# A change to a kernel

A Trainium2 kernel in raw Bass. Each change is traced through the code before it is run; then its result is given, and at the end why.

## The inputs

From the reference program:

~~~python
kernel_name = 'mk_decoder_preln_d2_seqx_r4_e046d4'
~~~

The reference program's inputs, by name, type and shape:

~~~text
x: float32 [4, 512, 512]
ctx_1024: float32 [4, 512, 256]
L0_attn_wq: float32 [2048, 512]
L0_attn_wk: float32 [512, 512]
L0_attn_wv: float32 [512, 512]
L0_attn_wo: float32 [512, 2048]
L0_xattn_Wq: float32 [128, 256]
L0_xattn_bq: float32 [128]
L0_xattn_Wk: float32 [128, 256]
L0_xattn_bk: float32 [128]
L0_ffn_lut: float32 [16]
L0_ffn_gate_idx: int32 [1376, 512]
L0_ffn_up_idx: int32 [1376, 512]
L0_ffn_down_idx: int32 [512, 1376]
L1_attn_W_attn: float32 [512, 1536]
L1_attn_W_proj: float32 [512, 512]
L1_attn_lambda_q1: float32 [512]
L1_attn_lambda_k1: float32 [512]
L1_attn_lambda_q2: float32 [512]
L1_attn_lambda_k2: float32 [512]
L1_xattn_in_proj_w: float32 [512, 256]
L1_xattn_conv_w: float32 [512, 4]
L1_xattn_conv_b: float32 [512]
L1_xattn_x_proj_w: float32 [48, 512]
L1_xattn_dt_proj_w: float32 [512, 16]
L1_xattn_dt_proj_b: float32 [512]
L1_xattn_A_log: float32 [512, 16]
L1_xattn_D: float32 [512]
L1_ffn_factors: float32 [8, 512, 512]
L1_ffn_bias: float32 [512]
~~~

## The kernel

This version passes the check below. Parts that the changes do not touch are left out, as marked.

~~~python
import math
from contextlib import ExitStack
import numpy as np
import concourse.bass as bass
from concourse import mybir
ALU = mybir.AluOpType
ACT = mybir.ActivationFunctionType
AX_X = mybir.AxisListType.X
F32 = mybir.dt.float32
F32R = mybir.dt.float32r
BF16 = mybir.dt.bfloat16
I32 = mybir.dt.int32
P = 128
B, T, D = 4, 512, 512
TT = T // P
KD = D // P
# ... lines 17 to 19 left out
HEADS, KV, HD = 16, 4, 128
REPS = HEADS // KV
# ... lines 22 to 24 left out
INTER = 1376
OT = -(-INTER // P)
LUT = 16
DH, DHD = 16, 16
LAMBDA_INIT = 0.8 - 0.6 * math.exp(-0.3 * 0)
DI, DS, DC, DR = 512, 16, 4, 16
ET = DI // P
# ... lines 32 to 38 stand in the diff
class Ring:
    def __init__(self, full, free, steps, last_steps=None):
        self.full, self.free = full, free
        self.place, self.per = self.deal(steps)
        self.last_place = self.place if last_steps is None else self.deal(last_steps)[0]
    def deal(self, steps):
        per, place = [0] * len(self.full), {}
        for n, step in enumerate(steps):
            b = n % len(self.full)
            assert step not in place, step
            place[step] = (b, per[b])
            per[b] += 1
        return place, per
# ... lines 52 to 56 left out
    def wait_free(self, eng, i, out=None, consumed=()):
# ... lines 58 to 64 left out
        for b, count in need.items():
            eng.wait_ge(self.free[b], i * self.per[b] + count + 1)
class Core:
    def __init__(self, nc):
        self.nc, self.taken = nc, []
    def sem(self, name):
        self.taken.append(self.nc.alloc_semaphore(name=name))
        return self.taken[-1]
    def sems(self, name, n):
        return [self.sem(f"{name}{k}") for k in range(n)]
# ... lines 75 to 78 left out
class Consts:
    def __init__(self, sb):
        self.ident = sb("ident", [P, P], F32)
# ... lines 82 to 88 stand in the diff
        self.waited = core.sem(f"{tag}_ln_waited")
        self.var_ready = core.sem(f"{tag}_ln_var")
# ... lines 91 to 96 left out
        self.xn = sb(f"{tag}_xn", [P, TT, D], F32)
def start_at_one(eng, *sems):
    for sem in sems:
        eng.sem_inc(sem, 1)
def wait_apart(eng, sem, value, waited):
    eng.wait_ge(sem, value)
    eng.sem_inc(waited, 1)
# ... lines 104 to 107 left out
def norm_stats(nc, dve, norm, x, i):
    for tt in range(TT):
        last = nc.vector.bn_stats(norm.stats[:, tt, :], x[:, i, tt, :])
    last.then_inc(norm.stats_done, 1)
    wait_apart(dve, norm.stats_done, i * 2 + 1, norm.waited)
    for tt in range(TT):
        last = nc.vector.bn_aggr(norm.mean_var[:, tt, :], norm.stats[:, tt, :])
    last.then_inc(norm.stats_done, 1)
# ... lines 116 to 120 left out
    for tt in range(TT):
# ... lines 122 to 131 left out
def norm_tensor(nc, pe, norm, ident, ring, banks, i, in_pass=None, tiles=range(KD)):
    pe.wait_ge(norm.xn_ready, (i + 1) * TT)
    for k in tiles:
        b, turn = ring.at(("xn", k), i if in_pass is None else in_pass)
        pe.wait_ge(ring.free[b], turn)
        for tt in range(TT):
# ... lines 138 to 140 left out
def stage_setup(core, sb, dram, x, consts):
# ... lines 142 to 144 left out
    with nc.Block() as block:
# ... lines 146 to 152 left out
        def _(dve):
            nc.vector.memset(consts.minus_half[:], -0.5)
            nc.vector.memset(consts.ones[:], 1.0)
            dve.wait_ge(loaded, 16 * 3)
            nc.vector.tensor_copy(consts.ident_bf[:], consts.ident[:])
            nc.vector.tensor_copy(consts.mask_bf[:], mask_f[:])
# ... lines 159 to 192 stand in the diff
            if n:
# ... lines 194 to 207 stand in the diff
        dve, mask, picks, s = self.nc.vector, self.mask, self.picks, n % 2
        dve.wait_ge(self.idx_in[s], (i * (self.PER_PASS // 2) + n // 2 + 1) * 16)
        self.own_step(i, n, 0)
# ... lines 211 to 223 stand in the diff
        for level in range(3):
# ... lines 225 to 231 stand in the diff
    nc = core.nc
    scale = 1.0 / math.sqrt(HD)
    wq = sb("a_wq", [P, KD, HEADS * HD], F32)
    wk = sb("a_wk", [P, KD, KV * HD], F32)
    wv = sb("a_wv", [P, KD, KV * HD], F32)
    wo = sb("a_wo", [P, HEADS, D], F32)
# ... lines 238 to 240 left out
    xn_t = sb("a_xn_t", [P, KD, T], F32)
# ... lines 242 to 252 left out
    banks = [psum(f"a_bank{b}", [P, 512], F32) for b in range(4)]
# ... lines 254 to 269 left out
    ring = Ring(core.sems("a_full", 4), core.sems("a_free", 4), steps(True), steps(False))
    first = Ring(core.sems("a_first_full", 4), core.sems("a_first_free", 4), xn_steps + proj(0) + v_steps)
    lookup = Lookup(core, sb, dram, scratch)
    w_in = {n: core.sem(f"a_in_{n}") for n in ("wk", "wv", "wo", "rope")}
    wq_in = core.sems("a_in_wq", KV)
    x_in = core.sem("a_in_x")
    swapped = core.sems("a_swapped", 2)
    by_sin = core.sem("a_by_sin")
    rope_done = core.sems("a_rope_done", 2)
    score_full = core.sems("a_score_full", 2)
    max_done = core.sem("a_max_done")
    neg_ready = core.sem("a_neg_ready")
    exp_done = core.sems("a_exp_done", 2)
# ... lines 283 to 289 left out
    def load_queries(eng, g):
        columns = slice(g * REPS * HD, (g + 1) * REPS * HD)
        eng.dma_start(wq[:, :, columns], dram["wq_t"].rearrange("(k p) o -> p k o", p=P)[:, :, columns]) \
            .then_inc(wq_in[g], 16)
    with nc.Block() as block:
        @block.sync
        def _(sp):
            sp.dma_start(wk[:], dram["wk_t"].rearrange("(k p) o -> p k o", p=P)).then_inc(w_in["wk"], 16)
            sp.dma_start(cos2[:], dram["cos2"]).then_inc(w_in["rope"], 16)
            sp.dma_start(sin2[:], dram["sin2"]).then_inc(w_in["rope"], 16)
            load_queries(sp, 0)
            sp.dma_start(wv[:], dram["wv_t"].rearrange("(k p) o -> p k o", p=P)).then_inc(w_in["wv"], 16)
# ... lines 302 to 306 left out
        def _(pe):
# ... lines 308 to 319 left out
            def scores(i, g, heads):
                for r in heads:
# ... lines 322 to 328 left out
                    for tt in range(TT):
# ... lines 330 to 332 left out
                        lo = P if tt == 0 else 0
# ... lines 334 to 337 left out
            def turn_probs(i, g, tt, prev):
                b, turn = ring.at(("turn", g, tt, prev), i)
                pe.wait_ge(ring.free[b], turn)
                lo = 0 if prev else P
# ... lines 342 to 362 left out
            def one_pass(i, more):
                for g in range(KV):
# ... lines 365 to 385 left out
                    pe.wait_ge(w_in["wo"], 16)
# ... lines 387 to 398 left out
            pe.wait_ge(w_in["wk"], 16)
            project(first, 0, 0, proj(0))
            pe.wait_ge(w_in["wv"], 16)
# ... lines 402 to 405 left out
        def _(act):
            def take(step, i, out, ring=ring):
                b, turn = ring.at(step, i)
                act.wait_ge(ring.full[b], turn)
                nc.scalar.copy(out, banks[b][:]).then_inc(ring.free[b], 1)
# ... lines 411 to 419 left out
            def swap(ring, in_pass, i, g, steps):
                for step in steps:
# ... lines 422 to 427 left out
                    nc.scalar.copy(rope_b[h:P, n % 2, :], banks[b][0:h, :]).then_inc(swapped[n % 2], 1)
            def features(ring, i):
                for k in (1, 3):
                    take(("xn", k), i, xn_t[:, k, :], ring)
# ... lines 432 to 434 left out
            def one_pass(i, more):
                for g in range(KV):
                    if g == KV - 1 and more:
                        features(ring, i)
# ... lines 439 to 443 left out
                    exponentials(i, g, (2,))
# ... lines 445 to 450 stand in the diff
                    for tt in range(TT):
                        take(("pv", g, tt), i, out_t[:, tt, :])
# ... lines 453 to 458 stand in the diff
            swap(first, 0, 0, 0, proj(0)[0:2])
            load_queries(act, 1)
            act.dma_start(wo[:], dram["wo_t"].rearrange("(h p) o -> p h o", p=P)).then_inc(w_in["wo"], 16)
# ... lines 462 to 469 left out
        def _(dve):
# ... lines 471 to 490 left out
            def features(ring, i):
                for k in (0, 2):
                    take(("xn", k), i, xn_t[:, k, :], ring)
# ... lines 494 to 534 left out
            dve.wait_ge(w_in["rope"], 32)
# ... lines 536 to 540 left out
        def _(pool):
# ... lines 542 to 558 left out
            def one_pass(i, more):
                for g in range(KV):
# ... lines 561 to 569 left out
                    probabilities(i, h + 3)
# ... lines 571 to 576 stand in the diff
            passes(pool, one_pass)
def stage_context(core, sb, psum, dram, x, consts, scratch):
    nc = core.nc
    ctx_t = sb("b_ctx_t", [P, B, KC, T], F32)
    w_in = core.sem("b_in_w")
    w_rest_in = core.sem("b_in_w_rest")
    stored = core.sem("b_stored")
    STORES = 4 * 16
# ... lines 585 to 590 left out
    xn_t = sb("b_xn_t", [P, KD, T], F32)
# ... lines 592 to 600 left out
    banks = [psum(f"b_bank{b}", [P, 512], F32) for b in range(NB)]
    xn_steps = [("xn", k) for k in range(KD)]
    turn_steps = [("turn", n) for n in range(TT)]
    ring = Ring(core.sems("b_full", NB), core.sems("b_free", NB),
# ... lines 605 to 626 left out
    m_ring = Ring(core.sems("m_full", 4), core.sems("m_free", 4),
# ... lines 628 to 641 left out
    factor_in = core.sems("r_factor_in", 2)
    factor_added = core.sem("r_factor_added")
    PER_PASS = RANK // B
    assert PER_PASS == 2
    with nc.Block() as block:
# ... lines 647 to 777 left out
        def _(dve):
            def add(i, tts):
                for tt in tts:
                    b, turn = ring.at(("out", tt), i)
                    dve.wait_ge(ring.full[b], turn)
                    nc.vector.tensor_tensor(x[:, i, tt, :], banks[b][:], x[:, i, tt, :], ALU.add) \
                        .then_inc(ring.free[b], 1)
# ... lines 785 to 787 left out
            def one_pass(i, more):
# ... lines 789 to 801 left out
                for tap in range(DC):
# ... lines 803 to 814 left out
                    if tap == 0:
                        for k in (0, 2):
                            b, turn = ring.at(("xn", k), i)
                            dve.wait_ge(ring.full[b], turn)
                            nc.vector.tensor_copy(xn_t[:, k, :], banks[b][:]).then_inc(ring.free[b], 1)
                b, turn = m_ring.at(("dbl",), i)
                dve.wait_ge(m_ring.full[b], turn)
                dve.wait_ge(stored, i * STORES + 1)
                nc.vector.tensor_copy(dbl[:], m_banks[b][0:DR + 2 * DS, :]).then_inc(m_ring.free[b], 1)
# ... lines 824 to 837 left out
                for et in range(ET):
                    dve.wait_ge(log_ready, i * ET + et + 1)
                    nc.vector.scalar_tensor_tensor(out=e[:, et, :], in0=one_e[:, et, :], scalar=1.0, in1=e[:, et, :],
                                                   op0=ALU.subtract, op1=ALU.subtract).then_inc(log_step, 1)
# ... lines 842 to 852 left out
        def _(pool):
            def one_pass(i, more):
# ... lines 855 to 858 left out
                for s in range(2):
                    pool.wait_ge(factor_in[s], i * 16 + 16)
                    pool.wait_ge(factor_added, i * PER_PASS + s + 1)
                    nc.gpsimd.tensor_tensor(factor_sum[:], factor_sum[:], factor[:, s], ALU.add) \
                        .then_inc(factor_added, 1)
                wait_apart(pool, stored, i * STORES + 1, waited)
# ... lines 865 to 882 left out
class Scan:
    N = 16 * 2 * B
    PAIRS = N // 2
    SLOTS = 5
    ROWS = 3
    def __init__(self, core, sb, psum, dram, scratch, consts):
        self.nc, self.dram, self.scratch, self.consts = core.nc, dram, scratch, consts
        self.a = sb("s_a", [P, ET, DS], F32)
        self.delta = sb("s_delta", [P, 2, 2, T], F32)
# ... lines 892 to 902 stand in the diff
        self.c_bank = [psum(f"s_c{k}", [P, T], F32) for k in range(2)]
# ... lines 904 to 906 left out
        self.pick_in = core.sem("s_pick_in")
        self.delta_in = core.sems("s_delta_in", 2)
        self.delta_u_in = core.sems("s_delta_u_in", 2)
        self.y_in = core.sem("s_y_in")
        self.b_in = core.sems("s_b_in", self.ROWS)
        self.c_in = core.sem("s_c_in")
        self.picked = core.sem("s_picked")
        self.c_rounded = core.sem("s_c_rounded")
        self.c_split = core.sem("s_c_split")
        self.stored = core.sem("s_stored")
# ... lines 917 to 919 left out
        self.c_spread = core.sem("s_c_spread")
# ... lines 921 to 923 left out
        self.y_taken = core.sem("s_y_taken")
# ... lines 925 to 930 stand in the diff
            sp.wait_ge(self.decayed, 32 * (h - 1))
        sp.dma_start(self.delta[:, s], self.scratch["delta"][i, :, own, :]).then_inc(self.delta_in[s], 16)
# ... lines 933 to 944 stand in the diff
            sp.wait_ge(self.fed, 2 * (r - self.ROWS) + 2)
        sp.dma_start(self.b_rows[:, s], self.scratch["bc"][i, n:n + 2, :].rearrange("(o n) t -> o n t", o=1)
                     .broadcast_to([P, 2, T])).then_inc(self.b_in[s], 16)
    def load_y(self, sp, h):
        if h:
            sp.wait_ge(self.stored, h * 16)
        sp.dma_start(self.y[:], self.scratch["y"][h // 2, :, h % 2 * 2:h % 2 * 2 + 2, :]).then_inc(self.y_in, 16)
    def store_half(self, sp, h):
        sp.wait_ge(self.y_taken, 2 * h + 2)
        sp.dma_start(self.scratch["y"][h // 2, :, h % 2 * 2:h % 2 * 2 + 2, :], self.y[:]) \
            .then_inc(self.stored, 16)
# ... lines 956 to 966 left out
        self.store_half(sp, 2 * B - 1)
# ... lines 968 to 983 stand in the diff
            pe.wait_ge(self.y_taken, 2 * h)
# ... lines 985 to 999 left out
    def scalar_setup(self, act):
# ... lines 1001 to 1014 stand in the diff
            act.wait_ge(self.delta_in[h % 2], (h // 2 + 1) * 16)
        for e in range(2):
            u = 2 * c + e
            if u >= 2:
# ... lines 1019 to 1026 stand in the diff
            pool.wait_ge(self.delta_u_in[h % 2], (h // 2 + 1) * 16)
        if c % 2 == 0:
            r = c // 2
            pool.wait_ge(self.b_in[r % self.ROWS], (r // self.ROWS + 1) * 16)
        if c >= self.SLOTS:
            pool.wait_ge(self.paired, (c - self.SLOTS) // 2 + 1)
        row = self.b_rows[:, c // 2 % self.ROWS, c % 2, :].rearrange("p (o t) -> p o t", o=1)
        pool.tensor_tensor(self.state[:, s], row.broadcast_to([P, 2, T]), self.delta_u[:, h % 2], ALU.mult) \
            .then_inc(self.fed, 1)
    def add_pair(self, pool, k):
# ... lines 1037 to 1039 left out
        pool.tensor_tensor(self.pair[:, k % 2], self.state[:, 2 * k % self.SLOTS], self.state[:, (2 * k + 1) % self.SLOTS],
                           ALU.add).then_inc(self.paired, 1)
# ... lines 1042 to 1044 left out
    def gpsimd(self, pool, c):
        if c % 2 == 1 and c >= 3:
            self.add_pair(pool, (c - 3) // 2)
        if c + 2 < self.N:
            self.feed(pool, c + 2)
    def gpsimd_end(self, pool):
        self.add_pair(pool, self.PAIRS - 1)
# ... lines 1052 to 1066 stand in the diff
        dve.wait_ge(self.decayed, u + 1)
        if e == 0:
            dve.wait_ge(self.fed, c + 1)
        dve.tensor_tensor_scan(self.state[:, s, e, :], self.decay[u % 2][:], self.state[:, s, e, :],
                               0.0, ALU.mult, ALU.add).then_inc(self.scanned, 1)
    def weigh(self, dve, c):
        s = c % self.SLOTS
        dve.wait_ge(self.scanned, 2 * c + 2)
        dve.wait_ge(self.c_spread, c + 1)
        row = self.c_bank[c % 2][:].rearrange("p (o t) -> p o t", o=1)
        dve.tensor_tensor(self.state[:, s], self.state[:, s], row.broadcast_to([P, 2, T]), ALU.mult) \
            .then_inc(self.weighed, 1)
    def take_y(self, dve, h):
        dve.wait_ge(self.y_in, (h + 1) * 16)
        dve.wait_ge(self.summed, 8 * h + 8)
        for e in range(2):
            dve.tensor_tensor(self.y[:, e, :], self.y_bank[e][:], self.y[:, e, :], ALU.add) \
                .then_inc(self.y_taken, 1)
    def vector(self, dve, c):
        self.scan(dve, c, 0)
# ... lines 1087 to 1094 stand in the diff
        self.weigh(dve, self.N - 1)
# ... lines 1096 to 1133 stand in the diff
        def _(pe):
            def wait_free(b, turn):
                if turn:
                    pe.wait_ge(free[b], turn)
            def features(i):
                pe.wait_ge(norm.xn_ready, (i + 1) * TT)
                for k in range(KD):
                    wait_free(k % 2, xn_turn(i, k))
                    for tt in range(TT):
                        mm = nc.tensor.transpose(banks[k % 2][:, tt * P:(tt + 1) * P],
                                                 norm.xn[:, tt, k * P:(k + 1) * P], consts.ident[:])
# ... lines 1145 to 1181 stand in the diff
                        scan.tensor(pe, 32 * i + c)
            scan.tensor_end(pe)
        @block.scalar
        def _(act):
# ... lines 1186 to 1210 stand in the diff
                nc.vector.tensor_tensor(h_t[0:width[o], o, :], banks[1][0:width[o], :],
                                        h_t[0:width[o], o, :], ALU.mult).then_inc(free[1], 1)
            def add(i, tt):
                dve.wait_ge(full[tt % 2], down_turn(i, tt) + 1)
                nc.vector.tensor_tensor(x[:, i, tt, :], banks[tt % 2][:], x[:, i, tt, :], ALU.add) \
# ... lines 1216 to 1234 stand in the diff
            norm_gpsimd(nc, pool, norm, consts.minus_half, 0)
            scan.gpsimd_setup(pool)
            for i in range(B):
                for j in range(PIECES):
                    if i + 1 < B and j == STATS_AT + 1:
# ... lines 1240 to 1243 left out
def stage_diff_attention(core, sb, psum, dram, x, consts, scratch):
    nc = core.nc
    E2 = 2 * DHD
    HG = P // E2
# ... lines 1248 to 1256 left out
    xn_t = sb("d_xn_t", [P, KD, T], F32)
    hi = sb("d_hi", [P, 2, T], F32R)
    lo = sb("d_lo", [P, 2, T], F32R)
# ... lines 1260 to 1267 left out
    banks = [psum(f"d_bank{b}", [P, 512], F32) for b in range(4)]
# ... lines 1269 to 1271 left out
    ROWS = HG * TT
# ... lines 1273 to 1288 left out
    ring = Ring(core.sems("d_full", 4), core.sems("d_free", 4), steps(True), steps(False))
    first = Ring(core.sems("d_first_full", 4), core.sems("d_first_free", 4),
                 xn_steps + [("q", 0), ("k", 0), ("q", 1), ("k", 1)] + v_steps
                 + rows_steps(0, 0, ROWS) + [("neg", 0)])
    w_in = core.sems("d_in_w", 4)
# ... lines 1294 to 1297 left out
    stacked = core.sems("d_stacked", 2)
    max_in = core.sem("d_max_in")
    prob_used = core.sem("d_prob_used")
    score_full = core.sems("d_score_full", 2)
    exp_done = core.sems("d_exp_done", 2)
# ... lines 1303 to 1306 left out
    FILLS = HG // 2 * TT
    with nc.Block() as block:
        @block.sync
        def _(sp):
# ... lines 1311 to 1314 left out
            for n in range(3):
                part = slice(n * D, (n + 1) * D)
# ... lines 1317 to 1336 left out
        def _(pe):
            start_at_one(pe, *exp_done, acc_free, *stacked, prob_used, acc_full, *ring.free, *first.free)
            def project(ring, in_pass, kind, g):
                b, turn = ring.at((kind, g), in_pass)
                pe.wait_ge(ring.free[b], turn)
                lo = "qk".index(kind) * D + g * P
# ... lines 1343 to 1367 left out
            def columns(n, g, st, half):
                if st == 0 and half == 0:
                    pe.wait_ge(max_in, n * 16 + 16)
                for s in range(2):
                    h = g * HG + 2 * half + s
                    pe.wait_ge(exp_done[s], n * FILLS + st * 2 + half + 1)
                    nc.tensor.matmul(score[s][:], ks[0:3 * E2 + 1, h, st * P:(st + 1) * P],
                                     qs[0:3 * E2 + 1, h, :], start=True, stop=True).then_inc(score_full[s], 1)
# ... lines 1376 to 1452 left out
        def _(act):
            def features(ring, in_pass):
                for k in (1, 3):
                    b, turn = ring.at(("xn", k), in_pass)
                    act.wait_ge(ring.full[b], turn)
                    nc.scalar.copy(xn_t[:, k, :], banks[b][:]).then_inc(ring.free[b], 1)
# ... lines 1459 to 1515 left out
        def _(dve):
            def features(ring, in_pass):
                for k in (0, 2):
                    b, turn = ring.at(("xn", k), in_pass)
                    dve.wait_ge(ring.full[b], turn)
                    nc.vector.tensor_copy(xn_t[:, k, :], banks[b][:]).then_inc(ring.free[b], 1)
# ... lines 1522 to 1625 left out
def stage_gate_and_mix(core, sb, psum, dram, x, consts, scratch):
# ... lines 1627 to 1637 left out
    xn_t = sb("r_xn_t", [P, KD, T], F32)
# ... lines 1639 to 1641 left out
    stored = core.sem("r_stored")
    banks = [psum(f"r_bank{b}", [P, 512], F32) for b in range(8)]
# ... lines 1644 to 1653 left out
    with nc.Block() as block:
# ... lines 1655 to 1700 left out
        def _(act):
# ... lines 1702 to 1706 left out
            def features(ring, in_pass):
                for k in range(KD):
                    b, turn = ring.at(("xn", k), in_pass)
                    act.wait_ge(ring.full[b], turn)
                    nc.scalar.copy(xn_t[:, k, :], banks[b][:]).then_inc(ring.free[b], 1)
# ... lines 1712 to 1721 left out
        def _(pool):
            def gate(ring, in_pass, i, before=True):
# ... lines 1724 to 1730 left out
            def add_bias(i):
                pool.wait_ge(norm.xn_ready, (i + 1) * TT)
                for tt in range(TT):
                    nc.gpsimd.tensor_tensor(x[:, i, tt, :], x[:, i, tt, :], bias[:], ALU.add).then_inc(biased, 1)
# ... lines 1735 to 1754 left out
        def _(dve):
# ... lines 1756 to 1768 left out
            def one_pass(i, more, more2):
# ... lines 1770 to 1775 left out
                for tt in range(TT):
# ... lines 1777 to 1779 left out
                    nc.vector.scalar_tensor_tensor(out=x[:, i, tt, :], in0=banks[b][:],
                                                   scalar=1.0 / math.sqrt(RANK), in1=x[:, i, tt, :],
                                                   op0=ALU.mult, op1=ALU.add).then_inc(ring.free[b], 1)
# ... lines 1783 to 1788 left out
def program(nc, dram):
    scratch = {
        "bc": nc.dram_tensor("scan_bc", [B, 2 * DS, T], F32, kind="Internal").ap(),
        "delta": nc.dram_tensor("scan_delta", [B, P, ET, T], F32, kind="Internal").ap(),
# ... lines 1793 to 1798 stand in the diff
        core = Core(nc)
# ... lines 1800 to 1802 left out
        sb, _ = keeper(whole)
        x = sb("x_res", [P, B, TT, D], F32)
# ... lines 1805 to 1813 left out
def laid_out(v):
    c = np.ascontiguousarray
    out = {
# ... lines 1817 to 1825 left out
        "m_dt_t": c(v["L1_xattn_dt_proj_w"].T), "m_a_log": v["L1_xattn_A_log"],
# ... lines 1827 to 1840 stand in the diff
                                   np.concatenate([part(1), part(3)], axis=2).reshape(D, D),
                                   w[:, 2 * D:]], axis=1))
    half = HD // 2
    inv_freq = (1.0 / np.float32(10000.0) ** (np.arange(half, dtype=np.float32) / np.float32(half)))
    freqs = np.outer(np.arange(T, dtype=np.float32), inv_freq.astype(np.float32))
    cos, sin = np.cos(freqs).T.astype(np.float32), np.sin(freqs).T.astype(np.float32)
    out["cos2"], out["sin2"] = c(np.concatenate([cos, cos])), c(np.concatenate([-sin, sin]))
    out["identity"] = np.eye(P, dtype=np.float32)
    row, col = np.arange(P)[:, None], np.arange(2 * P)[None, :]
    own = (col - P <= row) & (col >= P)
    seen = np.stack([own, own | ((col < P) & (row + P - col <= WINDOW))])
    out["masks"] = c(np.where(seen, 0.0, MASKED).astype(np.float32).transpose(1, 0, 2))
    q2 = (np.arange(P) // DHD) % 2
    out["rowsel"] = c(np.stack([1 - q2, q2], axis=1).astype(np.float32) * np.float32(DHD ** -0.5))
    return out
def kernel(**inputs):
# ... lines 1857 to 1860 left out
    dram = {n[3:]: nc.dram_tensor(n, a.shape, mybir.dt.from_np(a.dtype), kind="ExternalInput").ap()
            for n, a in arrays.items()}
    dram["out"] = nc.dram_tensor("out", [B, T, D], F32, kind="ExternalOutput").ap()
    program(nc, dram)
    return run_bass_kernel_spmd(nc, [arrays], core_ids=[0]).results[0]["out"]
~~~

## The check

Each version is built for the chip and then run in the instruction-level simulator with its race detector on. The run must end, and the outputs must be finite and agree with the reference within bounds. A version can fail by a data race, a semaphore race, a deadlock, NaN or inf, wrong values, a read of memory that it has not written, or a refusal by the build. The simulator fills memory that was never written with NaN and refuses most reads of bytes that still belong to an earlier tile.

## Change 1, to the kernel above

~~~diff
--- before.py
+++ after.py
@@ -32,7 +32,7 @@
 NQ = 4
 NS = 2
 RANK = 8
-W_UP, W_DOWN = KD * INTER, 2 * KD * INTER
+W_DOWN = 2 * KD * INTER
 W_ALL = W_DOWN + OT * D
 CHUNKS = 64
 CH = W_ALL // CHUNKS
@@ -82,7 +82,7 @@
         self.ident_bf = sb("ident_bf", [P, P], BF16)
         self.mask_bf = sb("mask_bf", [P, 2, 2 * P], BF16)
         self.minus_half = sb("minus_half", [P, TT], F32)
-        self.ones = sb("ones", [P, P], F32)
+        self.ones = sb("ones", [P, D // DH], F32)
 class Norm:
     def __init__(self, core, sb, tag):
         self.stats_done = core.sem(f"{tag}_ln_stats")
@@ -159,34 +159,54 @@
 class Lookup:
     PER_PASS = CHUNKS // B
     STEPS = 5
+    STORES = 3 * 16
     def __init__(self, core, sb, dram, scratch):
         self.nc, self.dram, self.scratch = core.nc, dram, scratch
         self.lut = sb("f_lut", [P, LUT], I32)
         self.lut_xor = sb("f_lut_xor", [P, LUT // 2], I32)
         self.idx = sb("f_idx", [P, 2, CH], I32)
-        self.mask = sb("f_mask", [P, 4, CH], I32)
-        self.picks = sb("f_picks", [P, LUT // 2, CH], I32)
+        self.mask = sb("f_mask", [P, 3, CH], I32)
+        self.picks = sb("f_picks", [P, LUT // 2 + 1, CH], I32)
+        self.hi = sb("f_hi", [P, CH], F32R)
+        self.lo = sb("f_lo", [P, CH], F32R)
         self.lut_in = core.sem("f_lut_in")
         self.lut_ready = core.sem("f_lut_ready")
         self.waited = core.sem("f_waited")
         self.idx_in = core.sems("f_idx_in", 2)
         self.step_done = core.sem("f_step")
-        self.stored = core.sem("f_stored")
+        self.rounded = core.sems("f_rounded", 2)
+        self.split = core.sems("f_split", 2)
+        self.stored = core.sems("f_stored", 2)
     def load_table(self, sp):
         sp.dma_start(self.lut[:], self.dram["lut"].bitcast(I32).rearrange("(o l) -> o l", o=1)
                      .broadcast_to([P, LUT])).then_inc(self.lut_in, 16)
+    def turn(self, i, n):
+        return i * (self.PER_PASS // 2) + n // 2
+    def place(self, n):
+        return 0 if n % 2 == 0 else LUT // 2
+    def chosen(self, n):
+        return self.picks[:, self.place(n), :]
+    def scalar(self, act, i, n):
+        act.wait_ge(self.step_done, self.step_value(i, n, self.STEPS))
+        act.wait_ge(self.stored[1 - n % 2], self.turn(i, n + 1) * self.STORES + 1)
+        self.nc.scalar.copy(self.hi[:], self.chosen(n).bitcast(F32)).then_inc(self.rounded[n % 2], 1)
+    def gpsimd(self, pool, i, n):
+        pool.wait_ge(self.rounded[n % 2], self.turn(i, n) + 1)
+        self.nc.gpsimd.tensor_tensor(self.lo[:], self.chosen(n).bitcast(F32),
+                                     self.hi[:].bitcast(F32), ALU.subtract).then_inc(self.split[n % 2], 1)
     def step_value(self, i, n, steps):
         return (i * self.PER_PASS + n) * self.STEPS + steps + 1
     def sync(self, sp, i):
         def store(n):
-            sp.wait_ge(self.step_done, self.step_value(i, n, self.STEPS))
-            sp.dma_start(self.scratch["weights"][:, bass.ds(i * (self.PER_PASS * CH) + n * CH, CH)],
-                         self.picks[:, 0, :]).then_inc(self.stored, 16)
+            columns = bass.ds(i * (self.PER_PASS * CH) + n * CH, CH)
+            done = self.stored[n % 2]
+            sp.wait_ge(self.split[n % 2], self.turn(i, n) + 2)
+            sp.dma_start(self.scratch["weights"][:, columns], self.chosen(n)).then_inc(done, 16)
+            sp.dma_start(self.scratch["weights_hi"][:, columns], self.hi[:].bitcast(F32)).then_inc(done, 16)
+            sp.dma_start(self.scratch["weights_lo"][:, columns], self.lo[:].bitcast(F32)).then_inc(done, 16)
         for n in range(self.PER_PASS):
-            if n == 1:
-                sp.wait_ge(self.step_done, self.step_value(i, 0, 0))
-            elif n > 1:
-                sp.wait_ge(self.step_done, self.step_value(i, n - 2, 1))
+            if n:
+                sp.wait_ge(self.step_done, self.step_value(i, n - 1, 0))
             sp.dma_start(self.idx[:, n % 2, :],
                          self.dram["idx"][:, bass.ds(i * (self.PER_PASS * CH) + n * CH, CH)]) \
                 .then_inc(self.idx_in[n % 2], 16)
@@ -194,14 +214,17 @@
                 store(n - 1)
         store(self.PER_PASS - 1)
     def sync_end(self, sp):
-        sp.wait_ge(self.stored, 16 * CHUNKS + 1)
+        for done in self.stored:
+            sp.wait_ge(done, self.STORES * (CHUNKS // 2) + 1)
     def vector_setup(self, dve):
-        start_at_one(dve, self.step_done, self.stored)
+        start_at_one(dve, self.step_done, *self.stored, *self.split)
         dve.wait_ge(self.lut_in, 16)
         pairs = self.lut[:].rearrange("p (j two) -> p j two", two=2)
         self.nc.vector.tensor_tensor(self.lut_xor[:], pairs[:, :, 0], pairs[:, :, 1], ALU.bitwise_xor) \
             .then_inc(self.lut_ready, 1)
         dve.wait_ge(self.lut_ready, 1)
+    def mask_of(self, n, bit):
+        return self.mask[:, bit, :] if bit < 3 else self.idx[:, n % 2, :]
     def own_step(self, i, n, steps):
         wait_apart(self.nc.vector, self.step_done, self.step_value(i, n, steps), self.waited)
     def pick(self, i, n):
@@ -211,13 +234,13 @@
         dve.tensor_scalar(mask[:, 0, :], self.idx[:, s, :], 31, 31,
                           ALU.logical_shift_left, ALU.arith_shift_right)
         for bit in range(1, 4):
-            last = dve.tensor_scalar(mask[:, bit, :], self.idx[:, s, :], 1 << bit, None, ALU.bitwise_and)
+            last = dve.tensor_scalar(self.mask_of(n, bit), self.idx[:, s, :], 1 << bit, None, ALU.bitwise_and)
         last.then_inc(self.step_done, 1)
         self.own_step(i, n, 1)
         for j in reversed(range(LUT // 2)):
             if j == 0:
-                dve.wait_ge(self.stored, (i * self.PER_PASS + n) * 16 + 1)
-            last = dve.tensor_scalar(picks[:, j, :], mask[:, 0, :], self.lut_xor[:, j:j + 1],
+                dve.wait_ge(self.stored[s], self.turn(i, n) * self.STORES + 1)
+            last = dve.tensor_scalar(picks[:, j or self.place(n), :], mask[:, 0, :], self.lut_xor[:, j:j + 1],
                                      self.lut[:, 2 * j:2 * j + 1], ALU.bitwise_and, ALU.bitwise_xor)
         last.then_inc(self.step_done, 1)
     def choose(self, i, n):
@@ -225,7 +248,7 @@
             self.own_step(i, n, 2 + level)
             half = 1 << level
             for j in range(0, LUT // 2, 2 * half):
-                last = self.nc.vector.copy_predicated(self.picks[:, j, :], self.mask[:, level + 1, :],
+                last = self.nc.vector.copy_predicated(self.picks[:, j or self.place(n), :], self.mask_of(n, level + 1),
                                                       self.picks[:, j + half, :])
             last.then_inc(self.step_done, 1)
 def stage_window_attention(core, sb, psum, dram, x, consts, scratch):
@@ -445,6 +468,7 @@
                     swap(*at, nxt[2:3])
                     exponentials(i, g, (3,))
                     swap(*at, nxt[3:])
+                    lookup.scalar(act, i, g * TT)
                     take(("turn", g, 0, 0), i, prob_t[:, 0, 0, :])
                     take(("turn", g, 1, 0), i, prob_t[:, 1, 0, :])
                     take(("turn", g, 1, 1), i, prob_t[:, 1, 1, :])
@@ -453,6 +477,9 @@
                         if tt + 2 < TT:
                             for prev in range(2):
                                 take(("turn", g, tt + 2, prev), i, prob_t[:, tt % 2, prev, :])
+                        if tt % 2 == 0:
+                            lookup.scalar(act, i, g * TT + 1 + tt // 2)
+                    lookup.scalar(act, i, g * TT + 3)
                 if more:
                     values(ring, i)
             features(first, 0)
@@ -571,6 +598,8 @@
                     rope_sums(*at, nxt[3:])
                     if g == KV - 2 and more:
                         norm_gpsimd(nc, pool, norm, consts.minus_half, i + 1)
+                    for n in range(TT):
+                        lookup.gpsimd(pool, i, g * TT + n)
             norm_gpsimd(nc, pool, norm, consts.minus_half, 0)
             pool.wait_ge(w_in["rope"], 32)
             rope_sums(first, 0, 0, 0, proj(0))
@@ -892,11 +921,11 @@
         self.delta_u = sb("s_delta_u", [P, 2, 2, T], F32)
         self.y = sb("s_y", [P, 2, T], F32)
         self.b_rows = sb("s_b_rows", [P, self.ROWS, 2, T], F32)
-        self.c_parts = sb("s_c_parts", [2 * DS, 2, T], F32R)
-        self.c_raw = sb("s_c_raw", [2 * DS, T], F32)
-        self.c_hi = sb("s_c_hi", [2 * DS, T], F32R)
-        self.pick_raw = sb("s_pick_raw", [2 * DS, DS + 1], F32)
-        self.c_pick = sb("s_c_pick", [2 * DS, DS], F32R)
+        self.c_parts = sb("s_c_parts", [P, T], F32R)
+        self.c_raw = sb("s_c_raw", [P, T], F32)
+        self.c_hi = sb("s_c_hi", [P, T], F32R)
+        self.pick_raw = sb("s_pick_raw", [P, B * DS + 1], F32)
+        self.c_pick = sb("s_c_pick", [P, B * DS], F32R)
         self.state = sb("s_state", [P, self.SLOTS, 2, T], F32)
         self.pair = sb("s_pair", [P, 2, 2, T], F32)
         self.decay = [psum(f"s_decay{k}", [P, T], F32) for k in range(2)]
@@ -925,6 +954,9 @@
     def sync_setup(self, sp):
         sp.dma_start(self.a[:], self.dram["m_a_log"].rearrange("(k p) n -> p k n", p=P)).then_inc(self.a_in, 16)
         sp.dma_start(self.pick_raw[:], self.dram["c_pick"]).then_inc(self.pick_in, 16)
+        for row in range(0, P, DS):
+            sp.dma_start(self.c_raw[row:row + DS, :], self.scratch["bc"][row // DS % B, DS:2 * DS, :]) \
+                .then_inc(self.c_in, 16)
     def load_half(self, sp, h):
         i, own, s = h // 2, slice(h % 2 * 2, h % 2 * 2 + 2), h % 2
         if h >= 2:
@@ -933,12 +965,6 @@
         if h >= 2:
             sp.wait_ge(self.fed, 16 * (h - 1))
         sp.dma_start(self.delta_u[:, s], self.scratch["delta_u"][i, :, own, :]).then_inc(self.delta_u_in[s], 16)
-        if h % 2 == 0:
-            if i:
-                sp.wait_ge(self.c_split, i)
-            for part in range(2):
-                sp.dma_start(self.c_raw[part * DS:(part + 1) * DS, :], self.scratch["bc"][i, DS:2 * DS, :]) \
-                    .then_inc(self.c_in, 16)
     def load_rows(self, sp, r):
         i, n, s = r // 16, r % 8 * 2, r % self.ROWS
         if r >= self.ROWS:
@@ -968,16 +994,14 @@
     def sync_end(self, sp):
         sp.wait_ge(self.stored, 2 * B * 16)
     def spread_c(self, pe, c):
-        i = c // 32
         if c == 0:
             pe.wait_ge(self.picked, 1)
-        if c % 32 == 0:
-            pe.wait_ge(self.c_split, i + 1)
+            pe.wait_ge(self.c_split, 1)
         if c >= 2:
             pe.wait_ge(self.weighed, c - 1)
-        n = c % 16
-        self.nc.tensor.matmul(self.c_bank[c % 2][:], self.c_pick[:, n:n + 1].broadcast_to([2 * DS, P]),
-                              self.c_parts[:, i % 2, :], start=True, stop=True).then_inc(self.c_spread, 1)
+        n = c // 32 * DS + c % 16
+        self.nc.tensor.matmul(self.c_bank[c % 2][:], self.c_pick[:, n:n + 1].broadcast_to([P, P]),
+                              self.c_parts[:], start=True, stop=True).then_inc(self.c_spread, 1)
     def sum_pair(self, pe, k):
         h = k // 8
         if k % 8 == 0 and h:
@@ -1001,14 +1025,10 @@
         act.wait_ge(self.a_in, 16)
         self.nc.scalar.activation(self.a[:], self.a[:], ACT.Exp).then_inc(self.a_step, 1)
         act.wait_ge(self.pick_in, 16)
-        self.nc.scalar.copy(self.c_pick[:], self.pick_raw[:, 0:DS]).then_inc(self.picked, 1)
-        self.round_c(act, 0)
+        self.nc.scalar.copy(self.c_pick[:], self.pick_raw[:, 0:B * DS]).then_inc(self.picked, 1)
+        act.wait_ge(self.c_in, P // DS * 16)
+        self.nc.scalar.copy(self.c_hi[:], self.c_raw[:]).then_inc(self.c_rounded, 1)
         act.wait_ge(self.a_step, 2)
-    def round_c(self, act, i):
-        act.wait_ge(self.c_in, (i + 1) * 32)
-        if i:
-            act.wait_ge(self.c_split, i)
-        self.nc.scalar.copy(self.c_hi[:], self.c_raw[:]).then_inc(self.c_rounded, 1)
     def scalar(self, act, c):
         h, n = c // 16, c % 16
         if n == 0:
@@ -1019,8 +1039,6 @@
                 act.wait_ge(self.scanned, u - 1)
             self.nc.scalar.activation(self.decay[u % 2][:], self.delta[:, h % 2, e, :], ACT.Exp,
                                       scale=self.a[:, h % 2 * 2 + e, n:n + 1]).then_inc(self.decayed, 1)
-        if c % 32 == 23 and c // 32 + 1 < B:
-            self.round_c(act, c // 32 + 1)
     def feed(self, pool, c):
         h, s = c // 16, c % self.SLOTS
         if c % 16 == 0:
@@ -1052,15 +1070,10 @@
     def vector_setup(self, dve):
         dve.wait_ge(self.a_step, 1)
         self.nc.vector.tensor_scalar(self.a[:], self.a[:], -1.0, None, ALU.mult).then_inc(self.a_step, 1)
-        self.split_c(dve, 0)
-    def split_c(self, dve, i):
-        if i == 0:
-            dve.wait_ge(self.pick_in, 16)
-        dve.wait_ge(self.c_rounded, i + 1)
-        if i >= 2:
-            dve.wait_ge(self.c_spread, 32 * (i - 1))
-        dve.scalar_tensor_tensor(out=self.c_parts[:, i % 2, :], in0=self.c_hi[:].bitcast(F32),
-                                 scalar=self.pick_raw[:, DS:DS + 1], in1=self.c_raw[:],
+        dve.wait_ge(self.pick_in, 16)
+        dve.wait_ge(self.c_rounded, 1)
+        dve.scalar_tensor_tensor(out=self.c_parts[:], in0=self.c_hi[:].bitcast(F32),
+                                 scalar=self.pick_raw[:, B * DS:B * DS + 1], in1=self.c_raw[:],
                                  op0=ALU.mult, op1=ALU.add).then_inc(self.c_split, 1)
     def scan(self, dve, c, e):
         u, s = 2 * c + e, c % self.SLOTS
@@ -1087,8 +1100,6 @@
         if c:
             self.weigh(dve, c - 1)
         self.scan(dve, c, 1)
-        if c % 32 == 24 and c // 32 + 1 < B:
-            self.split_c(dve, c // 32 + 1)
         if c % 16 == 3 and c > 16:
             self.take_y(dve, c // 16 - 1)
     def vector_end(self, dve):
@@ -1096,38 +1107,48 @@
         self.take_y(dve, 2 * B - 1)
 def stage_ffn(core, sb, psum, dram, x, consts, scratch):
     nc = core.nc
-    weights = sb("c_weights", [P, W_ALL], F32)
-    weights_in = core.sems("c_weights_in", OT)
+    SLOTS = 4
+    w_parts = sb("c_w_parts", [P, SLOTS, 2, 2 * KD * P], F32R)
+    w_down = sb("c_w_down", [P, OT, D], F32)
     norm = Norm(core, sb, "c")
-    xn_t = sb("c_xn_t", [P, KD, T], F32)
+    xn_parts = sb("c_xn_parts", [P, 2, KD, T], F32R)
     h_t = sb("c_h_t", [P, OT, T], F32)
     scan = Scan(core, sb, psum, dram, scratch, consts)
     banks = [psum(f"c_bank{b}", [P, 512], F32) for b in range(2)]
     full = core.sems("c_full", 2)
     free = core.sems("c_free", 2)
+    w_in = core.sems("c_w_in", SLOTS)
+    w_down_in = core.sem("c_w_down_in")
+    xn_rounded = core.sem("c_xn_rounded")
     width = [min(P, INTER - o * P) for o in range(OT)]
     FILLS = 2 * OT
     SPLIT = ((0, 4), (4, 8), (8, OT))
-    PIECES = FILLS + TT * len(SPLIT) + 1
-    USES = KD // 2 + OT + TT // 2
-    STATS_AT, NORM_AT = FILLS + 2, FILLS + 6
+    PARTS = len(SPLIT)
+    XN_AT = FILLS + 2 * PARTS
+    PIECES = FILLS + TT * PARTS + 1
+    USES = OT + TT // 2 + KD // 2
+    STATS_AT, NORM_AT = 8, 12
     chunks = [range(j * 32 // PIECES, (j + 1) * 32 // PIECES) for j in range(PIECES)]
-    xn_turn = lambda i, k: i * USES + k // 2
-    fill_turn = lambda i, o: i * USES + KD // 2 + o
-    down_turn = lambda i, tt: i * USES + KD // 2 + OT + tt // 2
-    EARLY = 2
-    def load_weights(eng, o):
-        def columns(a):
-            return a[:, 0:W_DOWN].rearrange("p (k o) -> p k o", o=INTER)[:, :, o * P:o * P + width[o]]
-        down = slice(W_DOWN + o * D, W_DOWN + (o + 1) * D)
-        eng.dma_start(columns(weights).bitcast(I32), columns(scratch["weights"])).then_inc(weights_in[o], 16)
-        eng.dma_start(weights[:, down].bitcast(I32), scratch["weights"][:, down]).then_inc(weights_in[o], 16)
+    def xn_turn(i, k):
+        return k // 2 if i == 0 else KD // 2 + (i - 1) * USES + OT + 1 + k // 2
+    def fill_turn(i, o):
+        return KD // 2 + i * USES + o
+    def down_turn(i, tt):
+        return KD // 2 + i * USES + OT + (0 if tt < 2 else 1 + (KD // 2 if i + 1 < B else 0))
+    def down_piece(j):
+        j -= FILLS if j < XN_AT else FILLS + 1
+        return divmod(j, PARTS)
+    def load_weights(eng, i, o):
+        n = i * OT + o
+        s, columns = n % SLOTS, slice(o * 2 * KD * P, o * 2 * KD * P + 2 * KD * width[o])
+        for part, name in enumerate(("weights_hi", "weights_lo")):
+            eng.dma_start(w_parts[:, s, part, 0:2 * KD * width[o]].bitcast(F32), scratch[name][:, columns]) \
+                .then_inc(w_in[s], 16)
     with nc.Block() as block:
         @block.sync
         def _(sp):
+            load_weights(sp, 0, 0)
             scan.sync_setup(sp)
-            for o in range(EARLY):
-                load_weights(sp, o)
             scan.sync(sp)
             scan.sync_end(sp)
         @block.tensor
@@ -1145,37 +1166,42 @@
                     mm.then_inc(full[k % 2], 1)
             def fill(i, j):
                 o, b = j // 2, j % 2
+                n = i * OT + o
                 if j == 0:
                     for k in (KD - 2, KD - 1):
                         pe.wait_ge(free[k % 2], xn_turn(i, k) + 1)
-                if i == 0 and b == 0:
-                    pe.wait_ge(weights_in[o], 32)
+                if b == 0:
+                    pe.wait_ge(w_in[n % SLOTS], (n // SLOTS + 1) * 32)
                 wait_free(b, fill_turn(i, o))
-                for k in range(KD):
-                    lo = b * W_UP + k * INTER + o * P
-                    mm = nc.tensor.matmul(banks[b][0:width[o], :], weights[:, lo:lo + width[o]], xn_t[:, k, :],
-                                          start=(k == 0), stop=(k == KD - 1))
+                terms = [(k, w, x_) for k in range(KD) for w, x_ in ((0, 0), (0, 1), (1, 0))]
+                for k, w, x_ in terms:
+                    at = (b * KD + k) * width[o]
+                    mm = nc.tensor.matmul(banks[b][0:width[o], :], w_parts[:, n % SLOTS, w, at:at + width[o]],
+                                          xn_parts[:, x_, k, :],
+                                          start=((k, w, x_) == terms[0]), stop=((k, w, x_) == terms[-1]))
                 mm.then_inc(full[b], 1)
             def down(i, tt, part):
                 b = tt % 2
                 if part == 0:
                     wait_free(b, down_turn(i, tt))
+                    if i == 0 and tt == 0:
+                        pe.wait_ge(w_down_in, 16)
                 pe.wait_ge(free[1], fill_turn(i, SPLIT[part][1] - 1) + 1)
                 for o in range(*SPLIT[part]):
                     mm = nc.tensor.matmul(banks[b][:], h_t[0:width[o], o, tt * P:(tt + 1) * P],
-                                          weights[0:width[o], W_DOWN + o * D:W_DOWN + (o + 1) * D],
-                                          start=(o == 0), stop=(o == OT - 1))
-                if part == len(SPLIT) - 1:
+                                          w_down[0:width[o], o, :], start=(o == 0), stop=(o == OT - 1))
+                if part == PARTS - 1:
                     mm.then_inc(full[b], 1)
             features(0)
             for i in range(B):
                 for j in range(PIECES):
                     if j < FILLS:
                         fill(i, j)
-                    elif j < PIECES - 1:
-                        down(i, *divmod(j - FILLS, len(SPLIT)))
-                    elif i + 1 < B:
-                        features(i + 1)
+                    elif j == XN_AT:
+                        if i + 1 < B:
+                            features(i + 1)
+                    else:
+                        down(i, *down_piece(j))
                     if i == 0 and j == 0:
                         scan.tensor_setup(pe)
                     for c in chunks[j]:
@@ -1186,25 +1212,40 @@
             def features(i):
                 for k in range(KD):
                     act.wait_ge(full[k % 2], xn_turn(i, k) + 1)
-                    nc.scalar.copy(xn_t[:, k, :], banks[k % 2][:]).then_inc(free[k % 2], 1)
+                    nc.scalar.copy(xn_parts[:, 0, k, :], banks[k % 2][:]).then_inc(xn_rounded, 1)
             def gate(i, o):
                 act.wait_ge(full[0], fill_turn(i, o) + 1)
                 nc.scalar.activation(h_t[0:width[o], o, :], banks[0][0:width[o], :], ACT.Silu) \
                     .then_inc(free[0], 1)
+            def load_ahead(n):
+                if n < B * OT:
+                    if n >= SLOTS:
+                        i, o = divmod(n - SLOTS, OT)
+                        act.wait_ge(full[1], fill_turn(i, o) + 1)
+                    load_weights(act, *divmod(n, OT))
+            for n in range(1, SLOTS):
+                load_ahead(n)
             scan.scalar_setup(act)
             features(0)
-            for o in range(EARLY, OT):
-                load_weights(act, o)
+            act.dma_start(w_down[:].bitcast(I32), scratch["weights"][:, W_DOWN:].rearrange("p (o d) -> p o d", d=D)) \
+                .then_inc(w_down_in, 16)
             for i in range(B):
                 for j in range(PIECES):
                     for c in chunks[j]:
                         scan.scalar(act, 32 * i + c)
                     if j < FILLS and j % 2 == 1:
                         gate(i, j // 2)
-                    if j == PIECES - 1 and i + 1 < B:
+                        if i * OT + j // 2 >= 1:
+                            load_ahead(i * OT + j // 2 + SLOTS - 1)
+                    if j == XN_AT and i + 1 < B:
                         features(i + 1)
         @block.vector
         def _(dve):
+            def features(i):
+                for k in range(KD):
+                    dve.wait_ge(xn_rounded, i * KD + k + 1)
+                    nc.vector.tensor_tensor(xn_parts[:, 1, k, :], banks[k % 2][:], xn_parts[:, 0, k, :].bitcast(F32),
+                                            ALU.subtract).then_inc(free[k % 2], 1)
             def lift(i, o):
                 dve.wait_ge(free[0], fill_turn(i, o) + 1)
                 dve.wait_ge(full[1], fill_turn(i, o) + 1)
@@ -1216,19 +1257,23 @@
                     .then_inc(free[tt % 2], 1)
             norm_stats(nc, dve, norm, x, 0)
             norm_apply(nc, dve, norm, x, 0)
+            features(0)
             scan.vector_setup(dve)
             for i in range(B):
                 for j in range(PIECES):
                     if 2 <= j <= FILLS and j % 2 == 0:
                         lift(i, j // 2 - 1)
-                    if j > FILLS and (j - FILLS) % len(SPLIT) == 0:
-                        add(i, (j - FILLS) // len(SPLIT) - 1)
+                    if j > FILLS and j != XN_AT + 1 and (j == XN_AT or down_piece(j)[1] == 0):
+                        add(i, 1 if j == XN_AT else down_piece(j)[0] - 1)
                     if i + 1 < B and j == STATS_AT:
                         norm_stats(nc, dve, norm, x, i + 1)
                     if i + 1 < B and j == NORM_AT:
                         norm_apply(nc, dve, norm, x, i + 1)
                     for c in chunks[j]:
                         scan.vector(dve, 32 * i + c)
+                    if j == XN_AT and i + 1 < B:
+                        features(i + 1)
+                add(i, TT - 1)
             scan.vector_end(dve)
         @block.gpsimd
         def _(pool):
@@ -1793,6 +1838,8 @@
         "delta_u": nc.dram_tensor("scan_delta_u", [B, P, ET, T], F32, kind="Internal").ap(),
         "factor_sum": nc.dram_tensor("mix_factors", [P, KD, D], F32, kind="Internal").ap(),
         "weights": nc.dram_tensor("ffn_weights", [P, W_ALL], I32, kind="Internal").ap(),
+        "weights_hi": nc.dram_tensor("ffn_weights_hi", [P, W_ALL], F32, kind="Internal").ap(),
+        "weights_lo": nc.dram_tensor("ffn_weights_lo", [P, W_ALL], F32, kind="Internal").ap(),
         "y": nc.dram_tensor("scan_y", [B, P, ET, T], F32, kind="Internal").ap(),
     }
     with ExitStack() as whole:
@@ -1827,14 +1874,15 @@
         "m_cols": c(np.concatenate([v["L1_xattn_conv_w"], v["L1_xattn_conv_b"][:, None],
                                     v["L1_xattn_dt_proj_b"][:, None], v["L1_xattn_D"][:, None]], axis=1)),
         "factors": v["L1_ffn_factors"], "bias": v["L1_ffn_bias"],
-        "c_pick": c(np.concatenate([np.tile(np.eye(DS), (2, 1)), -np.repeat([[0.0], [1.0]], DS, axis=0)], axis=1)
-                    .astype(np.float32)),
+        "c_pick": c(np.concatenate([np.tile(np.eye(B * DS), (2, 1)), -np.repeat([[0.0], [1.0]], B * DS, axis=0)],
+                                   axis=1).astype(np.float32)),
     }
     tiles = lambda a: a.reshape(-1, P, a.shape[1]).transpose(1, 0, 2).reshape(P, -1)
     down = np.zeros((OT * P, D), v["L0_ffn_down_idx"].dtype)
     down[:INTER] = v["L0_ffn_down_idx"].T
-    out["idx"] = c(np.concatenate([tiles(v["L0_ffn_gate_idx"].T), tiles(v["L0_ffn_up_idx"].T), tiles(down)],
-                                  axis=1))
+    gate, up = (tiles(v[f"L0_ffn_{n}_idx"].T).reshape(P, KD, INTER) for n in ("gate", "up"))
+    out["idx"] = c(np.concatenate([a[:, :, o * P:(o + 1) * P].reshape(P, -1) for o in range(OT) for a in (gate, up)]
+                                  + [tiles(down)], axis=1))
     w = v["L1_attn_W_attn"].reshape(D, 3 * D)
     part = lambda n: w[:, n * (D // 2):(n + 1) * (D // 2)].reshape(D, DH, DHD)
     out["d_w"] = c(np.concatenate([np.concatenate([part(0), part(2)], axis=2).reshape(D, D),
~~~

### Trace

1. The hunks, in order.
 - Constants: `W_UP` goes; `ones` shrinks from [P, 128] to [P, 32].
 - Lookup: `mask` goes 4 to 3 planes and `picks` 8 to 9. `hi` and `lo` (F32R) and the semaphores `rounded`, `split` and `stored` (two each) are added. Every chunk now makes three stores, and bit 3's mask is written over `idx`.
 - Attention: ACT gets `lookup.scalar` and Pool gets `lookup.gpsimd`.
 - Scan: the C rows of all four batches are loaded, rounded and split once, over 128 partitions; `round_c` and the later `split_c` calls go.
 - FFN: the resident `weights` become `w_parts` (4 slots) and `w_down`, and `xn_t` becomes `xn_parts`. New semaphores are `w_in`, `w_down_in` and `xn_rounded`. New turn formulas are added, and DVE gets `features`.
 - Host: scratch `weights_hi` and `weights_lo`, a new `c_pick`, and reordered `idx` columns.

2. Lookup, `idx` reuse. Does `self.mask_of(n, 3)` destroy codes still needed? The loop takes bits 1, 2, 3 in that order, so the bit 3 write is the last reader of the codes, in place and element for element. The load of chunk n waits for `step_value(i, n - 1, 0)`. For n=2 that is 1*5+0+1 = 6, meaning all five steps of chunk 0 are done, the level 2 `copy_predicated` included. Slot 0 is free by then. For n=0 of pass 1, the preceding `store(15)` on SP waited for `split[1]`, which follows all of chunk 15's steps.

3. Lookup, the chosen plane. Even chunks use plane 0 and odd chunks plane 8, so 9 planes suffice. Pick n=2 waits `stored[0] >= 1*48+1`, and chunk 0 gives 1+48 = 49. For i=1, n=0 it needs 8*48+1 = 385, which is eight even chunks. Counts agree, and `sync_end` asks 48*32+1 = 1537 on each.

4. Lookup, the single `hi` and `lo`. ACT at n=1 waits `stored[0] >= turn(0,2)*48+1 = 49`, so chunk 0's three DMAs have read everything. At n=2 it waits `stored[1] >= 49`, chunk 1. Pool writes `lo` after `rounded`, hence after that same wait. `split` starts at 1 and SP waits for turn+2, that is, Pool's increment. Two chunks of one parity are never in flight together, so no partial counts mix.

5. Could the attention engines block each other? ACT's `lookup.scalar` for 4g+1 needs chunk 4g stored, which needs Pool at the end of group g. Pool first needs `probabilities(i, h + 3)` and `rope_sums(*at, nxt[3:])`. The printed ACT `exponentials(i, g, (3,))` and `swap(*at, nxt[3:])` come before the lookup. DVE's placement of `pick` and `choose` is left out, so this part stays open.

6. Scan C. `row // DS % B` puts batches 0..3 in rows 0..63 and again in 64..127. Eight DMAs give 128 = `P // DS * 16`. `c_pick` is [128, 65]: column 64 is 0 for the upper half and -1 for the lower, so rows 64..127 hold raw minus hi. n = c//32*16 + c%16 reaches 63. PE waits for `picked` and `c_split` at c=0, and the tile never changes afterwards, so the dropped waits protected nothing that remains.

7. FFN layout and space. Block o starts at o*1024. For o=10 the width is 96: 10240 + 768 = 11008 = `W_DOWN`. The host concatenates gate then up, each k-major with that width, matching `at = (b * KD + k) * width[o]`. Bytes per partition: 32768 + 22528 + 16384 = 71680, against 66560 + 8192 = 74752 before. The stage does not grow there.

8. FFN slots. `load_ahead(4)` runs after gate(0,1) and waits `full[1] >= fill_turn(0, 0) + 1 = 3`, the last matmul of o=0 on bank 1. Slot 0's readers in bank 0 came earlier on PE, where matmuls complete in program order. Loads 1, 2, 3 precede without a wait. Waits of 32 per use match two DMAs.

9. FFN turns. Bank 0, pass 0: xn turns 0,1; fills 2..12; down tt=0 turn 13; xn of pass 1 turns 14,15; down tt=2 turn 16; pass 1 fills start at 2+15 = 17. `USES` = 11+2+2 = 15. With `XN_AT` = 22+6 = 28, down tiles 0 and 1 come at j=22..27, features at 28, then tiles 2 and 3. The sequence is consistent.

10. FFN start, the new DVE `features(0)`. What must have run before it can finish? It stands between `norm_apply(nc, dve, norm, x, 0)` and `scan.vector_setup(dve)`. Its first instruction is `dve.wait_ge(xn_rounded, i * KD + k + 1)`, so `xn_rounded >= 1`. The only increment is in ACT's `features`: `.then_inc(xn_rounded, 1)`.

11. ACT's order is `load_ahead(1..3)`, `scan.scalar_setup(act)`, `features(0)`. `scalar_setup` does the Exp with `.then_inc(self.a_step, 1)`, the copies to `c_pick` and `c_hi`, then `act.wait_ge(self.a_step, 2)`. The Exp brings `a_step` to 1. The second increment is DVE's `tensor_scalar(self.a[:], ..., -1.0, ...).then_inc(self.a_step, 1)` in `vector_setup`.

12. Does something else raise `a_step`? A head start of one would make `vector_setup`'s own `dve.wait_ge(self.a_step, 1)` pass before the Exp, and no printed line gives one. Before the change DVE reached `vector_setup` straight after `norm_apply`, which closed the chain. Now ACT stands at `a_step >= 2`, and DVE at `xn_rounded >= 1`, ahead of the instruction ACT needs. Each engine follows its own instruction stream, so DVE cannot skip the wait. This is a cycle on every schedule.

13. Followers. PE's `features(0)` fills banks 0 and 1 for k=0,1 and then waits for `free`, which only DVE's blocked `features` would give. SP later waits for `decayed` and `fed`. Nothing outside the pair can break the cycle.

14. Other places. In `features`, `xn_parts` part 1 is the PSUM value minus the rounded part, with one PSUM input, which is legal for DVE. ACT and DVE reads of one bank are ordered through `xn_rounded`. Pool's subtraction touches only SBUF. The Trainium skill does not say whether a DMA may fill an F32R tile, so a build refusal stays a small possibility.

15. Weighing. The lookup, C, slot and turn arithmetic holds. The certain fault is the ACT and DVE cycle at the start of the FFN stage, met on every schedule with no bad data before it. The expected outcome is a deadlock.

Verdict before the run: it deadlocks (chance of passing: 3 in 100).

### Result

The version deadlocked.

~~~text
DeadlockException: Deadlock detected!
simulate(): machine quiescent with 28 timeline(s) still parked — deadlock:
  core 0 I-10247: parked on SemWait { wait: SyncWait { sync_type: semaphore, id: 125, ant_name: Some("s_weighed"), wait_mode: sem_ge_imm, wait_value: Some(2), wait_reg: None }, receive_overhead_ns: 35 }
  core 0 I-5984: parked on SemWait { wait: SyncWait { sync_type: semaphore, id: 122, ant_name: Some("s_fed"), wait_mode: sem_ge_imm, wait_value: Some(6), wait_reg: None }, receive_overhead_ns: 0 }
  core 0 I-6168: parked on SemWait { wait: SyncWait { sync_type: semaphore, id: 131, ant_name: Some("c_free0"), wait_mode: sem_ge_imm, wait_value: Some(1), wait_reg: None }, receive_overhead_ns: 29 }
[cut]
~~~

## Trying a fix

Steps 10 to 12 found this cycle. `c_free0` at 1 is PE's wait for k=2 from step 13. `s_fed` at 6 is SP's `load_rows` r=5; `s_weighed` at 2 is likely Pool's first `add_pair`. Both follow the blocked DVE. The rest is cut.

~~~diff
--- before.py
+++ after.py
@@ -1258,6 +1258,6 @@
             norm_stats(nc, dve, norm, x, 0)
             norm_apply(nc, dve, norm, x, 0)
+            scan.vector_setup(dve)
             features(0)
-            scan.vector_setup(dve)
             for i in range(B):
                 for j in range(PIECES):
~~~

`vector_setup` needs only `a_step` 1, `pick_in` and `c_rounded`, all supplied before ACT waits for `a_step` 2. ACT then reaches its `features`, and DVE's follows. At `XN_AT` the chunk is c=25; DVE's `weigh` there takes 24, which PE likely spread by piece 27, so no second cycle shows. Space and counts do not change. The risk is a race or wrong values in the FFN stage, which the deadlock kept from running. Chance of passing: 85 in 100.

The patched version passed the check.

The run confirms that putting `scan.vector_setup(dve)` first removes the cycle and that no second fault the check can find lay behind it; the patched version was not run on a chip. It cures the fault and keeps the whole change. It does not over-order DVE's `features(0)`: every wait in `vector_setup` is met before ACT's own `features(0)` can raise `xn_rounded`. By the code, moving ACT's `features(0)` ahead of `scan.scalar_setup(act)` would also break the cycle (not run). The forecast's piece 27 rested on left-out PE lines.

## Why change 1 failed

The deciding rule comes from the Trainium skill's architecture page and the code: each engine has its own instruction stream and cannot pass its own wait. Before the change, no wait on ACT's `features` stood ahead of `vector_setup` on DVE, so DVE could always answer ACT's setup. By the code, semaphore values that no engine can raise would hang a chip as well (not run).

The trace in hindsight. The verdict was right, and steps 10 to 12 decided it by pairing `xn_rounded >= 1` on DVE with `a_step >= 2` on ACT. One sentence of step 14 is false, though the verdict did not rest on it: the Trainium skill's page "DMA: Bandwidth & Descriptors" does speak of this case. It says that a float32r destination always makes the DMA a cast, which only a DMA issued from GpSimd can do; the code's DMAs on SP and ACT name the destination as F32 instead, through `.bitcast(F32)`. The patched version settles for the build that `w_parts` may be filled this way from the scratch tensors `weights_hi` and `weights_lo`. It also keeps the lookup order in attention, so its pass settles step 5's open point for the simulator. Neither is shown on a chip.

To carry over. When a new wait is placed ahead of a setup call on one engine, list what that setup signals and check whether the engine that must satisfy the new wait first waits, directly or through other engines, for one of those signals.
